# Pacing of the indirect row gathers on the GpSimd queue in the graph layers

A Trainium2 kernel in raw Bass, reviewed for correctness before it was run.

## The reference

~~~python
import numpy as np
import jax
import jax.numpy as jnp
def _softmax(x, axis=-1):
    return jax.nn.softmax(x, axis=axis)
def _gelu(x):
    return jax.nn.gelu(x, approximate=True)
def _silu(x):
    return jax.nn.silu(x)
def _sigmoid(x):
    return jax.nn.sigmoid(x)
def _layernorm(x, axis=-1, eps=1e-05):
    m = jnp.mean(x, axis=axis, keepdims=True)
    v = jnp.var(x, axis=axis, keepdims=True)
    return (x - m) / jnp.sqrt(v + eps)
def _scatter_add(tgt, idx, src, axis=0):
    return tgt.at[idx].add(src)
def _segment_sum(src, seg, n):
    return jax.ops.segment_sum(src, seg, n)
kernel_name = 'mk_gnn_ffn_d2_gnn_r8_2bf898'
def setup_inputs(seed: int=0):
    np.random.seed(seed)
    _w = jnp.asarray
    def _rec_inputs():
        import jax
        import jax.numpy as jnp
        _gk = jax.random.key(seed)
        x = -0.0003713 + 1 * jax.random.normal(jax.random.fold_in(_gk, 1), (6250, 256), jnp.float32)
        _s = jax.random.randint(jax.random.fold_in(_gk, 2), (50000,), 0, 6250, jnp.int32)
        _d = jax.random.randint(jax.random.fold_in(_gk, 3), (50000,), 0, 6250, jnp.int32)
        _loop = jnp.arange(6250, dtype=jnp.int32)
        src = jnp.concatenate([_s, _d, _loop])
        dst = jnp.concatenate([_d, _s, _loop])
        _o = jnp.argsort(dst, stable=True)
        src = src[_o]
        dst = dst[_o]
        edge_attr_3 = -1.09012e-05 + 0.99985 * jax.random.normal(jax.random.fold_in(_gk, 12), (106250, 3), jnp.float32)
        return (x, src, dst, edge_attr_3)
    x, src, dst, edge_attr_3 = _rec_inputs()
    def _L0_gnn_setup():
        import jax, jax.numpy as jnp
        import numpy as np
        N = 6250
        E = 50000
        IN = 256
        H = 8
        D = 32
        EF = 3
        key = jax.random.key(seed)
        ks = jax.random.split(key, 8)
        x = jax.random.normal(ks[0], (N, IN), dtype=jnp.float32)
        edge_index = jax.random.randint(ks[1], (2, E), 0, N, dtype=jnp.int64)
        edge_attr = jax.random.normal(ks[2], (E, EF), dtype=jnp.float32)
        W = jax.random.normal(ks[3], (H * D, IN), dtype=jnp.float32) * np.float32(np.sqrt(2.0 / (IN + H * D)))
        a_src = jax.random.normal(ks[4], (H, D), dtype=jnp.float32) * np.float32(np.sqrt(2.0 / (H + D)))
        a_dst = jax.random.normal(ks[5], (H, D), dtype=jnp.float32) * np.float32(np.sqrt(2.0 / (H + D)))
        edge_W = jax.random.normal(ks[6], (H * D, EF), dtype=jnp.float32) * np.float32(np.sqrt(2.0 / (EF + H * D)))
        edge_b = jnp.zeros((H * D,), dtype=jnp.float32)
        bias = jnp.zeros((H * D,), dtype=jnp.float32)
        return {'x': x, 'W': W, 'a_src': a_src, 'a_dst': a_dst, 'edge_W': edge_W, 'edge_b': edge_b, 'bias': bias, 'edge_attr': edge_attr, 'edge_index': edge_index}
    _L0_gnn_all = _L0_gnn_setup()
    _L0_gnn_in = {k: v for k, v in _L0_gnn_all.items() if k in ('W', 'a_src', 'a_dst', 'edge_W', 'edge_b', 'bias')}
    del _L0_gnn_all
    def _L0_ffn_setup():
        import jax, jax.numpy as jnp
        import numpy as np
        DIM = 256
        H = 8
        D = 64
        G = 64
        INNER = H * D
        SCALE = D ** (-0.5)
        key = jax.random.key(seed)
        ks = jax.random.split(key, 12)
        B, N = (4, 2048)
        x = jax.random.normal(ks[0], (B, N, DIM), dtype=jnp.float32)
        s = lambda fan_in: 1.0 / np.sqrt(fan_in)
        W_fx = jax.random.normal(ks[1], (DIM, INNER), dtype=jnp.float32) * s(DIM)
        b_fx = jnp.zeros((INNER,), dtype=jnp.float32)
        W_x = jax.random.normal(ks[2], (DIM, INNER), dtype=jnp.float32) * s(DIM)
        b_x = jnp.zeros((INNER,), dtype=jnp.float32)
        A = jax.random.normal(ks[3], (G, D), dtype=jnp.float32)
        Q, _ = jnp.linalg.qr(A.T)
        W_slice = Q[:, :G].astype(jnp.float32)
        b_slice = jnp.zeros((G,), dtype=jnp.float32)
        W_q = jax.random.normal(ks[4], (D, D), dtype=jnp.float32) * s(D)
        W_k = jax.random.normal(ks[5], (D, D), dtype=jnp.float32) * s(D)
        W_v = jax.random.normal(ks[6], (D, D), dtype=jnp.float32) * s(D)
        W_out = jax.random.normal(ks[7], (INNER, DIM), dtype=jnp.float32) * s(INNER)
        b_out = jnp.zeros((DIM,), dtype=jnp.float32)
        temperature = jnp.ones((1, H, 1, 1), dtype=jnp.float32) * 0.5
        return {'x': x, 'W_fx': W_fx, 'b_fx': b_fx, 'W_x': W_x, 'b_x': b_x, 'W_slice': W_slice, 'b_slice': b_slice, 'W_q': W_q, 'W_k': W_k, 'W_v': W_v, 'W_out': W_out, 'b_out': b_out, 'temperature': temperature}
    _L0_ffn_all = _L0_ffn_setup()
    _L0_ffn_in = {k: v for k, v in _L0_ffn_all.items() if k in ('W_fx', 'b_fx', 'W_x', 'b_x', 'W_slice', 'b_slice', 'W_q', 'W_k', 'W_v', 'W_out', 'b_out', 'temperature')}
    del _L0_ffn_all
    def _L1_gnn_setup():
        import jax, jax.numpy as jnp
        import numpy as np
        N_NODES = 6250
        N_EDGES = 100000
        DIM = 256
        NUM_HEADS = 8
        key = jax.random.key(seed)
        k_x, k_wu, k_bu, k_wv, k_src, k_dst = jax.random.split(key, 6)
        x = jax.random.normal(k_x, (N_NODES, DIM), dtype=jnp.float32)
        W_u = jax.random.normal(k_wu, (NUM_HEADS, DIM), dtype=jnp.float32) * (1.0 / np.sqrt(DIM))
        b_u = jax.random.normal(k_bu, (NUM_HEADS,), dtype=jnp.float32) * 0.01
        W_v = jax.random.normal(k_wv, (NUM_HEADS, DIM), dtype=jnp.float32) * (1.0 / np.sqrt(DIM))
        src = jax.random.randint(k_src, (N_EDGES,), 0, N_NODES, dtype=jnp.int32)
        dst = jax.random.randint(k_dst, (N_EDGES,), 0, N_NODES, dtype=jnp.int32)
        return {'x': x, 'W_u': W_u, 'b_u': b_u, 'W_v': W_v, 'src': src, 'dst': dst}
    _L1_gnn_all = _L1_gnn_setup()
    _L1_gnn_in = {k: v for k, v in _L1_gnn_all.items() if k in ('W_u', 'b_u', 'W_v')}
    del _L1_gnn_all
    def _L1_ffn_setup():
        import jax, jax.numpy as jnp
        import numpy as np
        TOP_K = 2
        LN_EPS = 1e-05
        key = jax.random.key(seed)
        ks = jax.random.split(key, 8)
        B, S, D, E, H = (16, 1024, 256, 8, 1024)
        x = jax.random.normal(ks[0], (B, S, D), dtype=jnp.float32)
        Wr = jax.random.normal(ks[1], (D, E), dtype=jnp.float32) * 0.1
        br = jnp.zeros((E,), dtype=jnp.float32)
        ln_g = jnp.ones((E, D), dtype=jnp.float32)
        ln_b = jnp.zeros((E, D), dtype=jnp.float32)
        W1 = jax.random.normal(ks[2], (E, D, H), dtype=jnp.float32) * (1.0 / np.sqrt(D))
        b1 = jnp.zeros((E, H), dtype=jnp.float32)
        W2 = jax.random.normal(ks[3], (E, H, D), dtype=jnp.float32) * (1.0 / np.sqrt(H))
        b2 = jnp.zeros((E, D), dtype=jnp.float32)
        return {'x': x, 'Wr': Wr, 'br': br, 'ln_g': ln_g, 'ln_b': ln_b, 'W1': W1, 'b1': b1, 'W2': W2, 'b2': b2}
    _L1_ffn_all = _L1_ffn_setup()
    _L1_ffn_in = {k: v for k, v in _L1_ffn_all.items() if k in ('Wr', 'br', 'ln_g', 'ln_b', 'W1', 'b1', 'W2', 'b2')}
    del _L1_ffn_all
    return {'x': x, 'src': src, 'dst': dst, 'edge_attr_3': edge_attr_3, 'L0_gnn_W': _L0_gnn_in['W'], 'L0_gnn_a_src': _L0_gnn_in['a_src'], 'L0_gnn_a_dst': _L0_gnn_in['a_dst'], 'L0_gnn_edge_W': _L0_gnn_in['edge_W'], 'L0_gnn_edge_b': _L0_gnn_in['edge_b'], 'L0_gnn_bias': _L0_gnn_in['bias'], 'L0_ffn_W_fx': _L0_ffn_in['W_fx'], 'L0_ffn_b_fx': _L0_ffn_in['b_fx'], 'L0_ffn_W_x': _L0_ffn_in['W_x'], 'L0_ffn_b_x': _L0_ffn_in['b_x'], 'L0_ffn_W_slice': _L0_ffn_in['W_slice'], 'L0_ffn_b_slice': _L0_ffn_in['b_slice'], 'L0_ffn_W_q': _L0_ffn_in['W_q'], 'L0_ffn_W_k': _L0_ffn_in['W_k'], 'L0_ffn_W_v': _L0_ffn_in['W_v'], 'L0_ffn_W_out': _L0_ffn_in['W_out'], 'L0_ffn_b_out': _L0_ffn_in['b_out'], 'L0_ffn_temperature': _L0_ffn_in['temperature'], 'L1_gnn_W_u': _L1_gnn_in['W_u'], 'L1_gnn_b_u': _L1_gnn_in['b_u'], 'L1_gnn_W_v': _L1_gnn_in['W_v'], 'L1_ffn_Wr': _L1_ffn_in['Wr'], 'L1_ffn_br': _L1_ffn_in['br'], 'L1_ffn_ln_g': _L1_ffn_in['ln_g'], 'L1_ffn_ln_b': _L1_ffn_in['ln_b'], 'L1_ffn_W1': _L1_ffn_in['W1'], 'L1_ffn_b1': _L1_ffn_in['b1'], 'L1_ffn_W2': _L1_ffn_in['W2'], 'L1_ffn_b2': _L1_ffn_in['b2']}
def reference(x, src, dst, edge_attr_3, L0_gnn_W, L0_gnn_a_src, L0_gnn_a_dst, L0_gnn_edge_W, L0_gnn_edge_b, L0_gnn_bias, L0_ffn_W_fx, L0_ffn_b_fx, L0_ffn_W_x, L0_ffn_b_x, L0_ffn_W_slice, L0_ffn_b_slice, L0_ffn_W_q, L0_ffn_W_k, L0_ffn_W_v, L0_ffn_W_out, L0_ffn_b_out, L0_ffn_temperature, L1_gnn_W_u, L1_gnn_b_u, L1_gnn_W_v, L1_ffn_Wr, L1_ffn_br, L1_ffn_ln_g, L1_ffn_ln_b, L1_ffn_W1, L1_ffn_b1, L1_ffn_W2, L1_ffn_b2):
    import jax
    import jax.numpy as jnp
    def _L0_gnn_ref(x, W, a_src, a_dst, edge_W, edge_b, bias, edge_attr, edge_index):
        import jax, jax.numpy as jnp
        import numpy as np
        N = 6250
        E = 50000
        IN = 256
        H = 8
        D = 32
        EF = 3
        n = x.shape[0]
        h = (x @ W.T).reshape(n, H, D)
        src, dst = (edge_index[0], edge_index[1])
        h_src = h[src]
        h_dst = h[dst]
        alpha = jnp.einsum('ehd,hd->eh', h_src, a_src) + jnp.einsum('ehd,hd->eh', h_dst, a_dst)
        enc = jax.nn.relu(edge_attr @ edge_W.T + edge_b).reshape(-1, H, D)
        alpha = alpha + jnp.sum(enc * h_dst, axis=-1)
        alpha = jnp.where(alpha >= 0, alpha, 0.2 * alpha)
        amax = jax.ops.segment_max(alpha, dst, num_segments=n)
        ex = jnp.exp(alpha - amax[dst])
        denom = jax.ops.segment_sum(ex, dst, num_segments=n)
        attn = ex / jnp.maximum(denom[dst], 1e-10)
        out = jax.ops.segment_sum(h_src * attn[..., None], dst, num_segments=n)
        return out.reshape(n, H * D) + bias
    def _L0_ffn_ref(x, W_fx, b_fx, W_x, b_x, W_slice, b_slice, W_q, W_k, W_v, W_out, b_out, temperature):
        import jax, jax.numpy as jnp
        import numpy as np
        DIM = 256
        H = 8
        D = 64
        G = 64
        INNER = H * D
        SCALE = D ** (-0.5)
        B, N, _ = x.shape
        fx_mid = (x @ W_fx + b_fx).reshape(B, N, H, D).transpose(0, 2, 1, 3)
        x_mid = (x @ W_x + b_x).reshape(B, N, H, D).transpose(0, 2, 1, 3)
        temp = jnp.clip(temperature, 0.1, 5.0)
        slice_weights = jax.nn.softmax((x_mid @ W_slice + b_slice) / temp, axis=-1)
        slice_norm = slice_weights.sum(axis=2)
        slice_token = jnp.einsum('bhnc,bhng->bhgc', fx_mid, slice_weights)
        slice_token = slice_token / (slice_norm[..., None] + 1e-05)
        q = slice_token @ W_q
        k = slice_token @ W_k
        v = slice_token @ W_v
        attn = jax.nn.softmax(jnp.einsum('bhgc,bhkc->bhgk', q, k) * SCALE, axis=-1)
        out_slice = jnp.einsum('bhgk,bhkc->bhgc', attn, v)
        out_x = jnp.einsum('bhgc,bhng->bhnc', out_slice, slice_weights)
        out_x = out_x.transpose(0, 2, 1, 3).reshape(B, N, INNER)
        return out_x @ W_out + b_out
    def _L1_gnn_ref(x, W_u, b_u, W_v, src, dst):
        import jax, jax.numpy as jnp
        import numpy as np
        N_NODES = 6250
        N_EDGES = 100000
        DIM = 256
        NUM_HEADS = 8
        n_nodes, dim = x.shape
        num_heads = W_u.shape[0]
        head_dim = dim // num_heads
        s_u = x @ W_u.T + b_u
        s_v = x @ W_v.T
        e = s_u[src] + s_v[dst]
        e = jnp.where(e >= 0, e, 0.2 * e)
        m = jax.ops.segment_max(e, dst, num_segments=n_nodes)
        e_exp = jnp.exp(e - m[dst])
        denom = jax.ops.segment_sum(e_exp, dst, num_segments=n_nodes)
        probs = e_exp / denom[dst]
        xh = x.reshape(n_nodes, head_dim, num_heads)
        msg = xh[src] * probs[:, None, :]
        out = jax.ops.segment_sum(msg, dst, num_segments=n_nodes)
        return out.reshape(n_nodes, dim)
    def _L1_ffn_ref(x, Wr, br, ln_g, ln_b, W1, b1, W2, b2):
        import jax, jax.numpy as jnp
        import numpy as np
        TOP_K = 2
        LN_EPS = 1e-05
        B, S, D = x.shape
        N = B * S
        xt = x.reshape(N, D)
        logits = xt @ Wr + br
        probs = jax.nn.softmax(logits, axis=-1)
        top_p, top_idx = jax.lax.top_k(probs, TOP_K)
        weights = top_p / top_p.sum(axis=-1, keepdims=True)
        mu = xt.mean(axis=-1, keepdims=True)
        var = ((xt - mu) ** 2).mean(axis=-1, keepdims=True)
        xn = (xt - mu) * jax.lax.rsqrt(var + LN_EPS)
        xe = xn[None, :, :] * ln_g[:, None, :] + ln_b[:, None, :]
        h = jax.nn.gelu(jnp.einsum('end,edh->enh', xe, W1) + b1[:, None, :], approximate=False)
        y = jnp.einsum('enh,ehd->end', h, W2) + b2[:, None, :]
        y_tok = jnp.transpose(y, (1, 0, 2))
        sel = jnp.take_along_axis(y_tok, top_idx[:, :, None], axis=1)
        out = (weights[:, :, None] * sel).sum(axis=1)
        return out.reshape(B, S, D)
    edge_index = jnp.stack([src, dst])
    x = x + _L0_gnn_ref(_layernorm(x, axis=-1), L0_gnn_W, L0_gnn_a_src, L0_gnn_a_dst, L0_gnn_edge_W, L0_gnn_edge_b, L0_gnn_bias, edge_attr_3, edge_index)
    x = x + _L0_ffn_ref(_layernorm(x, axis=-1)[None], L0_ffn_W_fx, L0_ffn_b_fx, L0_ffn_W_x, L0_ffn_b_x, L0_ffn_W_slice, L0_ffn_b_slice, L0_ffn_W_q, L0_ffn_W_k, L0_ffn_W_v, L0_ffn_W_out, L0_ffn_b_out, L0_ffn_temperature)[0]
    x = x + _L1_gnn_ref(_layernorm(x, axis=-1), L1_gnn_W_u, L1_gnn_b_u, L1_gnn_W_v, src, dst)
    x = x + _L1_ffn_ref(_layernorm(x, axis=-1)[None], L1_ffn_Wr, L1_ffn_br, L1_ffn_ln_g, L1_ffn_ln_b, L1_ffn_W1, L1_ffn_b1, L1_ffn_W2, L1_ffn_b2)[0]
    return x
_drawn_inputs = setup_inputs
def setup_inputs(seed=0):
    import zlib
    import numpy as np
    out = dict(_drawn_inputs(seed))
    spreads = {'L0_gnn_edge_b': (0.0, 0.1),
     'L0_gnn_bias': (0.0, 0.1),
     'L0_ffn_b_fx': (0.0, 0.1),
     'L0_ffn_b_x': (0.0, 0.452),
     'L0_ffn_b_slice': (0.0, 0.414),
     'L0_ffn_b_out': (0.0, 0.1),
     'L0_ffn_temperature': (0.5, 0.6),
     'L1_ffn_br': (0.0, 0.1),
     'L1_ffn_ln_g': (1.0, 0.2),
     'L1_ffn_ln_b': (0.0, 0.1),
     'L1_ffn_b1': (0.0, 0.1),
     'L1_ffn_b2': (0.0, 0.1)}
    factors = {'L0_ffn_W_slice': 3.607, 'L0_ffn_W_q': 8.0, 'L0_ffn_W_k': 8.0, 'L1_gnn_b_u': 39.74}
    for name, (base, spread) in spreads.items():
        noise = np.random.default_rng([zlib.crc32(name.encode()), seed]).standard_normal(out[name].shape)
        drawn = base * np.exp(spread * noise) if base else spread * noise
        out[name] = jnp.asarray(drawn.astype(out[name].dtype))
    for name, factor in factors.items():
        out[name] = (out[name] * factor).astype(out[name].dtype)
    return out
~~~

## The kernel before

This version passed the check below.

Parts that the change does not touch are left out, as marked.

~~~python
import numpy as np
import concourse.bass as bass
from concourse import mybir
from contextlib import ExitStack
F32 = mybir.dt.float32
BF16 = mybir.dt.bfloat16
I32 = mybir.dt.int32
ALU = mybir.AluOpType
ACT = mybir.ActivationFunctionType
AX = mybir.AxisListType.X
N = 6250
E = 106250
D = 256
H = 8
HD = D // H
P = 125
NT = N // P
EP = E // P
Q = 128
QT = -(-N // Q)
NPAD = QT * Q
QL = N - (QT - 1) * Q
C = 4
WIN = 8
CLOG, WLOG = 2, 3
REC = 4 * C
NB = 64
RW = D + 2 * H
RX = RW + D
CMAX = (E // C + 3 * QT + 6 * WIN) // 4 * 4
WMAX = (E // (WIN * C) + 2 * QT + 8) // 4 * 4
BIG = 1e30
LN_EPS = 1e-5
G = 64
FH = 8
X = 8
HID = 1024
MT = 106
LEAST = -(-2 * N // Q) // 2 * 2
KC = HID // 128
XW = D + 4
class Chain:
# ... lines 43 to 49 left out
    def wait(self, n=None):
        self.eng.wait_ge(self.sem, self.base + (self.n if n is None else n))
    def enter(self, i, k):
        self.outer, self.k, self.n0 = self.base, k, self.n
# ... lines 54 to 66 left out
class Mem:
# ... lines 68 to 74 left out
    def sb(self, name, shape, dt=F32):
        return self.stack.enter_context(self.nc.sbuf_tensor(name, shape, dt))
    def ps(self, name, shape, dt=F32):
        return self.stack.enter_context(self.nc.psum_tensor(name, shape, dt))
    def sem(self, name):
        self.sems.append(self.nc.alloc_semaphore(name))
        return self.sems[-1]
class Norm:
# ... lines 83 to 88 left out
    def statistics(self, eng, v, x):
        n = self.unroll
        with eng.Fori(0, self.nt // n) as u:
            for r in range(n):
                self.tile(v, n * u + r, x[:, bass.ds(n * u + r, 1), :])
# ... lines 94 to 107 left out
def sort_nodes(nc, K, ins, dr):
    with ExitStack() as stack:
        m = Mem(nc, stack)
        J, R, RB, W, GT, PG, B = 2, 10, 5, 10, 10, 5, 2
        EJ = EP // J
        OHW = NT * NB
        PF = P // 16 * 16
# ... lines 115 to 193 left out
        UR = 3
        cols = [(a, min(a + 8, NT)) for a in range(0, NT, 8)]
        lanes = (slice(0, PF), slice(PF, P))
        with nc.Block() as block:
# ... lines 198 to 275 left out
            def _(dve):
# ... lines 277 to 301 left out
                for t in range(half):
                    norm.tile(v, t, x[:, t:t + 1, :])
# ... lines 304 to 307 left out
                for t in range(half, NT):
                    norm.tile(v, t, x[:, t:t + 1, :])
# ... lines 310 to 389 left out
            def _(act):
# ... lines 391 to 408 left out
                def rows(u, r, early):
# ... lines 410 to 413 left out
                    s.activation(row[:, r % RB, :], pH[r % 2][:, 0:RW], ACT.Copy).then_inc(row_ok, 1)
                def group(u, first, last_group):
                    for r in range(W):
                        if r < W - 1 or not last_group:
                            normed(u, r + 1)
                        turned(u, r)
                        if r > 0:
                            rows(u, r - 1, first and r - 1 < RB)
                    rows(u, W - 1, False)
                normed(0, 0)
                paired(act, NT // W, group)
            @block.tensor
            def _(pe):
# ... lines 427 to 444 left out
                def product(t, b, early):
# ... lines 446 to 451 left out
                    last.then_inc(h_ok, 1)
                def group(u, first, last_group):
                    for r in range(W):
                        if r < W - 1 or not last_group:
                            turn(W * u + (r + 1), (r + 1) % 2)
                        product(W * u + r, r % 2, first and r < 2)
                def ranks():
                    pe.wait_ge(hot_ok, 1)
# ... lines 460 to 492 left out
def windows(nc, K, dr, m, dall):
    T = lambda n: m.sem("x_" + n)
    GT = 7
    GS = QT // GT
# ... lines 497 to 567 left out
            for g in range(GS):
                ts = slice(g * GT, (g + 1) * GT)
                if g:
                    dve.wait_ge(masked, g)
                ch.link(v.tensor_tensor(mk[:], over(K["iota64"][:, 0:WIN * C], 1, GT), over(K["deg"][:, ts], 2, WIN * C), ALU.is_ge))
                dve.wait_ge(win_in[g], 16 * GT)
                src = win[:, ts, :, 0]
                v.scalar_tensor_tensor(src, mk[:], float(N), src, ALU.mult, ALU.max).then_inc(masked, 1)
            dve.sem_inc(stored, 1)
            t0 = dve.value_load(K["wt"][0:1, QT + 1:QT + 2], min_val=0, max_val=QT - 1)
            with dve.Fori(0, QT - t0) as u:
                t = nc.s_assert_within(u + t0, 0, QT - 1)
                lo = dve.value_load(K["wt"][0:1, bass.ds(t, 1)], min_val=0, max_val=WMAX - 1)
                hi = dve.value_load(K["wt"][0:1, bass.ds(t + 1, 1)], min_val=1, max_val=WMAX)
                tc = bass.ds(t, 1)
                v.memset(kcur[:], float(WIN * C)).then_inc(kset, 1)
                with dve.Fori(lo, hi) as f:
                    dve.wait_ge(kset, u + 1)
                    dve.sem_inc(pace, 1)
                    dve.wait_ge(stored, f + 1)
                    dve.sem_inc(pace, 1)
                    xc = Chain(dve, xch, 6 * f)
                    xc.link(v.tensor_tensor(shift[:], kcur[:], K["cap"][:, tc], ALU.min))
                    v.tensor_scalar(midx[:], K["rp"][:, tc], shift[:], float(E - 1), ALU.add, ALU.min).then_inc(midx_ok, 1)
                    xc.link(v.tensor_tensor(left[:], K["deg"][:, tc], shift[:], ALU.subtract))
                    xc.link(v.tensor_scalar(mmk[:], K["iota64"][:, 0:WIN * C], left[:], float(N), ALU.is_ge, ALU.mult))
                    xc.link(v.scalar_tensor_tensor(mdest[:], shift[0:1, :], 1.0 / C, K["ct"][0:1, tc], ALU.mult, ALU.add))
                    xc.link(v.tensor_scalar(kcur[:], kcur[:], float(WIN * C), None, ALU.add))
                    dve.wait_ge(more_in, 16 * f + 16)
                    dve.sem_inc(pace, 1)
                    xc.link(v.tensor_tensor(more[:, :, 0], more[:, :, 0], mmk[:], ALU.max))
                    dve.sem_inc(more_ok, 1)
        @block.scalar
        def _(act):
            store(act, "act", range(GT // 2))
            act.sem_inc(all_put, 1)
        @block.sync
        def _(sp):
            at = lambda ap: sp.value_load(ap, min_val=0, max_val=CMAX - WIN)
            to = at(K["end"][:])
            sp.wait_ge(tail_ok, 1)
            sp.dma_start(to_slots(to), flat(tailw[:])).then_inc(tail_out, 16)
            store(sp, "sp", range(GT // 2, GT))
            sp.wait_ge(tail_out, 16)
            sp.wait_ge(all_put, 1)
            with sp.Fori(0, count(sp)) as f:
                sp.wait_ge(more_ok, f + 1)
                sp.sem_inc(pace, 1)
                to = at(mdest[:])
                sp.dma_start(to_slots(to), flat(more[:])).then_inc(more_out, 16)
                sp.wait_ge(more_out, 16 * f + 16)
                sp.sem_inc(stored, 1)
def graph(nc, K, ins, dr, layer):
    first_layer = layer == 0
    vscale = layer == 1
    rows_d, xk = dr[f"rows{layer}"], K["x"]
    L = f"g{layer}_"
    MW = D + H
    with ExitStack() as stack:
        m = Mem(nc, stack)
        if first_layer:
            dall = m.sb(L + "dall", [Q, QT, RX])
            with ExitStack() as s2:
                windows(nc, K, dr, Mem(nc, s2), dall)
        R = 4
        recs = m.sb(L + "recs", [Q, R, REC])
        rows = m.sb(L + "rows", [Q, R, C, RW])
        msg = m.sb(L + "msg", [Q, 2, C, MW])
        al = m.sb(L + "al", [Q, 2, (C + 1) * H])
        dd = m.sb(L + "dd", [Q, 2, (C + 1) * H])
        cs = m.sb(L + "cs", [Q, 2, H])
        accs = m.sb(L + "accs", [Q, MW])
        den = m.sb(L + "den", [Q, H])
        if not vscale:
            accf = m.sb(L + "accf", [Q, MW])
        pA = m.ps(L + "pA", [Q, 2, 512])
        pp = m.ps(L + "pp", [Q, 512])
        if first_layer:
            LW = HD + 2
            ew = m.sb(L + "ew", [128, C, D])
            prod = m.sb(L + "prod", [Q, 2, C * H, LW])
            recT = m.sb(L + "recT", [128, 2, Q])
            pE = m.ps(L + "pE", [Q, 2, C * D])
            pRT = m.ps(L + "pRT", [REC, 512])
        else:
            sdst = K["sdst"]
            fin = m.sb(L + "fin", [Q, D])
        S = lambda n: m.sem(L + n)
        rec_in = [S(f"rec_in{r}") for r in range(R)]; rows_in = [S(f"rows_in{r}") for r in range(R)]
        rows_ok = S("rows_ok"); w_in = S("w_in"); w_zero = S("w_zero"); pace = S("pace"); cch = S("cch"); fch = S("fch")
        recT_ps = S("recT_ps"); recT_ok = S("recT_ok"); enc_ok = S("enc_ok"); enc_free = S("enc_free"); lane_ok = S("lane_ok")
        dd_ok = S("dd_ok"); pp_ok = S("pp_ok"); cs_ok = S("cs_ok"); msg_ok = S("msg_ok"); acc_ok = S("acc_ok"); agg_ok = S("agg_ok"); x_ok = S("x_ok")
        row_of = lambda ap: ap.rearrange("p a h -> p (a h)")
        by_head = lambda ap: ap.rearrange("p (h w) -> p h w" if first_layer else "p (w h) -> p h w", h=H)
        by_chunk_head = lambda ap: ap.rearrange("p a c (h w) -> p (a c) h w" if first_layer else "p a c (w h) -> p (a c) h w", h=H)
        def bounds(eng, t):
            return (eng.value_load(K["ct"][0:1, bass.ds(t, 1)], min_val=0, max_val=CMAX - 2 * WIN),
                    eng.value_load(K["lt"][0:1, bass.ds(t, 1)], min_val=2, max_val=CMAX - WIN))
        def by_tile(eng, body, end):
            def tile(t, lo, last):
                body(t, lo, True, False, False)
                with eng.Fori(lo + 1, last) as i:
                    body(t, i, False, False, False)
                body(t, last, False, True, isinstance(t, int) and t == QT - 1)
                return last
            tile(0, 0, bounds(eng, 0)[1])
            with eng.Fori(1, QT - 1) as t:
                tile(t, *bounds(eng, t))
            end(tile(QT - 1, *bounds(eng, QT - 1)))
        with nc.Block() as block:
            @block.sync
            def _(sp):
                n2 = groups(sp, K)
                if first_layer:
                    sp.wait_ge(w_zero, 2)
                    for j in range(C):
                        sp.dma_start(ew[4 * j + 1:4 * j + 4, j, :], ins["L0_gnn_edge_WT"]).then_inc(w_in, 16)
                        sp.dma_start(ew[REC:REC + 1, j, :], ins["L0_gnn_edge_b"].unsqueeze(0)).then_inc(w_in, 16)
                def load(u, r):
                    sp.dma_start(recs[:, r, :], dr["slots"][:, bass.ds(4 * u + r, 1), :].rearrange("q a c -> q (a c)").bitcast(F32)).then_inc(rec_in[r], 16)
                def relay(u, r):
                    sp.wait_ge(rows_in[r], 16 * C * (u + 1))
                    sp.sem_inc(rows_ok, 1)
                for r in range(R):
                    load(0, r)
                with sp.Fori(0, n2 + (2 if first_layer else 1)) as u:
                    for r in range(R):
                        relay(u, r)
                        if first_layer:
                            sp.wait_ge(recT_ps, 4 * u + (r + 1))
                            sp.sem_inc(pace, 1)
                        load(u + 1, r)
                if first_layer:
                    for r in range(R):
                        sp.wait_ge(rec_in[r], 16 * (n2 + 3))
                        sp.sem_inc(pace, 1)
                else:
                    for r in range(R):
                        relay(n2 + 1, r)
            @block.gpsimd
            def _(pool):
                n2 = groups(pool, K)
                def gather(u, first):
                    for r in range(R):
                        pool.wait_ge(rec_in[r], 16 * u + 16)
                        pool.sem_inc(pace, 1)
                        if not first:
                            pool.wait_ge(msg_ok, 4 * (u - 1) + (r + 1))
                            pool.sem_inc(pace, 1)
                        for j in range(C):
                            pool.indirect_dma_start(out=rows[:, r, j, :], out_offset=None, in_=rows_d,
                                                    in_offset=bass.IndirectOffsetOnAxis(ap=recs[:, r, 4 * j:4 * j + 1].bitcast(I32), axis=0)
                                                    ).then_inc(rows_in[r], 16)
                gather(0, True)
                with pool.Fori(1, n2 + 2) as u:
                    gather(u, False)
            @block.tensor
            def _(pe):
                t_ = nc.tensor
                n2 = groups(pe, K)
                def transpose(u, r):
                    first = isinstance(u, int) and u == 0 and r == 0
                    u, r = u + r // R, r % R
                    pe.wait_ge(rec_in[r], 16 * u + 16)
                    if not first:
                        pe.sem_inc(pace, 1)
                        pe.wait_ge(recT_ok, 4 * u + r)
                    t_.transpose(pRT[:, 0:Q], recs[:, r, :], K["ident"][:]).then_inc(recT_ps, 1)
                def encode(i, b, early):
                    pe.wait_ge(recT_ok, i + 1)
                    if not early:
                        pe.sem_inc(pace, 1)
                        pe.wait_ge(enc_free, i - 1)
                    for c in range(0, C * D, 512):
                        last = t_.matmul(pE[:, b, c:c + 512], recT[:, b, :], ew[:].rearrange("p c d -> p (c d)")[:, c:c + 512], start=True, stop=True)
                    last.then_inc(enc_ok, 1)
                def aggregate(i, b):
                    pe.wait_ge(msg_ok, i + 1)
                    pe.sem_inc(pace, 1)
                    for j in range(C):
                        t_.matmul(pA[:, b, 0:MW], K["ident"][:], msg[:, b, j, :], start=(j == 0), stop=False)
                    pe.wait_ge(acc_ok, i + 1)
                    t_.matmul(pA[:, b, 0:MW], K["ident"][:], accs[:], start=False, stop=True).then_inc(agg_ok, 1)
                def group(u, first):
                    for r in range(R):
                        i = 4 * u + r
                        if first_layer:
                            encode(i + 2, r % 2, False)
                            transpose(u, r + 3)
                        if not (first and r == 0):
                            aggregate(i - 1, (r - 1) % 2)
                pe.wait_ge(w_zero, 3)
                t_.matmul(pA[:, 1, 0:MW], K["ident"][:], accs[:], start=True, stop=True).then_inc(agg_ok, 1)
                if first_layer:
                    pe.wait_ge(w_in, 32 * C)
                    transpose(0, 0)
                    transpose(0, 1)
                    encode(0, 0, True)
                    transpose(0, 2)
                    encode(1, 1, True)
                peeled(pe, n2 + 2, group)
                aggregate(4 * n2 + 7, 1)
            @block.scalar
            def _(act):
                s = nc.scalar
                def record(i, b):
                    act.wait_ge(recT_ps, i + 1)
                    act.sem_inc(pace, 1)
                    s.activation(row_of(recT[0:REC, b, :]) if not isinstance(b, int) else recT[0:REC, b, :], pRT[:, 0:Q], ACT.Copy).then_inc(recT_ok, 1)
                def lanes(t, i):
                    act.wait_ge(rows_ok, i + 1)
                    act.sem_inc(pace, 1)
                    to = prod[:, bass.ds(i % 2, 1), :, :].rearrange("p a (c h) w -> p (a c) h w", h=H)
                    s.activation(to[:, :, :, HD], rows[:, bass.ds(i % R, 1), :, D:D + H].rearrange("p a c w -> p (a c) w"), ACT.Copy)
                    s.activation(to[:, :, :, HD + 1], over(row_of(dall[:, bass.ds(t, 1), D + H:RW]), 1, C), ACT.Copy).then_inc(lane_ok, 1)
                def body(t, i, opens, closes, ends):
                    b2 = bass.ds(i % 2, 1)
                    if first_layer and not ends:
                        lanes(t + 1 if closes else t, i + 1)
                    act.wait_ge(dd_ok, i + 1)
                    act.sem_inc(pace, 1)
                    if vscale and not (isinstance(i, int) and i == 0):
                        act.wait_ge(agg_ok, i)
                        act.sem_inc(pace, 1)
                    d_ = row_of(dd[:, b2, :])
                    s.activation(by_chunk_head(msg[:, b2, :, :])[:, :, :, HD], d_[:, 0:C * H].rearrange("p (c h) -> p c h", h=H), ACT.Exp)
                    if vscale and opens:
                        s.activation(row_of(cs[:, b2, :]), d_[:, 0:H], ACT.Copy, scale=0.0)
                    elif vscale:
                        s.activation(row_of(cs[:, b2, :]), d_[:, C * H:], ACT.Exp)
                    s.activation(pp[:, 0:C * H], d_[:, 0:C * H], ACT.Exp).then_inc(pp_ok, 1)
                    if first_layer:
                        record(i + 3, bass.ds((i + 1) % 2, 1))
                    if vscale:
                        return
                    act.wait_ge(agg_ok, i + 1)
                    act.sem_inc(pace, 1)
                    of, to = row_of(pA[:, bass.ds((i + 1) % 2, 1), 0:MW]), accs[:]
                    if opens:
                        s.activation(accf[:], of, ACT.Copy).then_inc(cs_ok, 1)
                        s.activation(to, of, ACT.Copy, scale=0.0).then_inc(acc_ok, 1)
                    else:
                        s.activation(cs[:, 0, :], d_[:, C * H:], ACT.Exp).then_inc(cs_ok, 1)
                        act.wait_ge(cs_ok, i + 1)
                        act.sem_inc(pace, 1)
                        of, to = by_head(of), by_head(to)
                        for h in range(H):
                            last = s.activation(to[:, h, :], of[:, h, :], ACT.Copy, scale=cs[:, 0, h:h + 1])
                        last.then_inc(acc_ok, 1)
                if first_layer:
                    act.wait_ge(w_zero, 3)
                    record(0, 0)
                    record(1, 1)
                    record(2, 0)
                    lanes(0, 0)
                by_tile(act, body, lambda n: None)
            @block.vector
            def _(dve):
                v = nc.vector
                NL = 3
                v.memset(al[:], 0.0).then_inc(w_zero, 1)
                if first_layer:
                    v.memset(recT[:], 1.0)
                    v.memset(ew[:], 0.0).then_inc(w_zero, 1)
                v.memset(accs[:], 0.0).then_inc(w_zero, 1 if first_layer else 2)
                dve.wait_ge(w_zero, 3)
                heads = lambda ap: ap.rearrange("p (c h) -> p c h", h=H)
                def products(t, i):
                    dve.wait_ge(enc_ok, i + 1)
                    dve.sem_inc(pace, 1)
                    b2 = bass.ds(i % 2, 1)
                    to = prod[:, b2, :, 0:HD].rearrange("p a (c h) w -> p (a c) h w", h=H)
                    v.scalar_tensor_tensor(to, row_of(pE[:, b2, :]).rearrange("p (c h w) -> p c h w", c=C, h=H), 0.0,
                                           over(by_head(row_of(dall[:, bass.ds(t, 1), 0:D])), 1, C), ALU.max, ALU.mult).then_inc(enc_free, 1)
                def messages(i):
                    b2, b4 = bass.ds(i % 2, 1), bass.ds(i % R, 1)
                    dve.wait_ge(pp_ok, i + 1)
                    dve.sem_inc(pace, 1)
                    if first_layer:
                        to, of, by = by_chunk_head(msg[:, b2, :, :])[:, :, :, 0:HD], by_chunk_head(rows[:, b4, :, 0:D]), over(heads(pp[:, 0:C * H]), 3, HD)
                    else:
                        chans = lambda ap: ap.rearrange("p a c (w h) -> p (a c) w h", h=H)
                        to, of, by = chans(msg[:, b2, :, 0:D]), chans(rows[:, b4, :, 0:D]), over(heads(pp[:, 0:C * H]), 2, HD)
                    v.tensor_tensor(to, of, by, ALU.mult).then_inc(msg_ok, 1)
                def rescale(i):
                    dve.wait_ge(agg_ok, i + 1)
                    dve.sem_inc(pace, 1)
                    of = by_head(row_of(pA[:, bass.ds((i + 1) % 2, 1), 0:MW]))
                    v.tensor_tensor(by_head(accs[:]), of, over(row_of(cs[:, bass.ds(i % 2, 1), :]), 2, HD + 1), ALU.mult).then_inc(acc_ok, 1)
                def finish(t, got):
                    fc = Chain(dve, fch, (2 if first_layer else 3) * t)
                    fc.link(v.tensor_scalar(den[:], by_head(got)[:, :, HD], 1e-10, None, ALU.max))
                    fc.link(v.reciprocal(den[:], den[:]))
                    if first_layer:
                        to = row_of(dall[:, bass.ds(t, 1), 0:D])
                        v.tensor_tensor(by_head(to), by_head(got)[:, :, 0:HD], over(den[:], 2, HD), ALU.mult)
                    else:
                        fc.link(v.tensor_tensor(heads(fin[:]), heads(got[:, 0:D]), over(den[:], 1, HD), ALU.mult))
                        to = row_of(xk[:, bass.ds(t, 1), :])
                        v.tensor_tensor(to, to, fin[:], ALU.add).then_inc(x_ok, 1)
                def body(t, i, opens, closes, ends):
# ... lines 869 to 874 left out
                    if first_layer:
# ... lines 876 to 879 left out
                        ch.link(v.reduce_sum(sc, prod[:, b2, :, :].rearrange("p a g w -> p (a g) w"), axis=AX), wait=False)
                    else:
                        dve.wait_ge(rows_ok, i + 1)
                        dve.sem_inc(pace, 1)
# ... lines 884 to 886 left out
                    ch.link(v.scalar_tensor_tensor(sc, sc, 0.2, sc, ALU.mult, ALU.max))
                    n = C if opens else C + 1
                    ch.link(v.reduce_max(mnb, alb[:, 0:n * H].rearrange("p (c h) -> p h c", h=H), axis=AX))
                    v.tensor_tensor(heads(row_of(dd[:, b2, :])[:, 0:n * H]), heads(alb[:, 0:n * H]), over(mnb, 1, n), ALU.subtract).then_inc(dd_ok, 1)
# ... lines 891 to 897 left out
                    if first_layer and not ends:
                        products(t + 1 if closes else t, i + 1)
                    messages(i)
                    if vscale and opens and not start:
# ... lines 902 to 924 left out
def slice_ffn(nc, K, ins, dr):
    with ExitStack() as stack:
        m = Mem(nc, stack)
        INNER = FH * G
        NU = QT // 2
# ... lines 930 to 942 left out
        with ExitStack() as s2:
            m2 = Mem(nc, s2)
            T = lambda n: m2.sem("f0_" + n)
# ... lines 946 to 1006 left out
        with ExitStack() as s2:
            m2 = Mem(nc, s2)
            T = lambda n: m2.sem("f1_" + n)
            XB, W = 6, 6
# ... lines 1011 to 1023 left out
            with nc.Block() as block:
                @block.tensor
                def _(pe):
# ... lines 1027 to 1035 left out
                    def logits(u, r, early):
# ... lines 1037 to 1042 left out
                        last.then_inc(lg_ok, 1)
                    def group(u, first, last_group):
                        for r in range(W + 1 if last_group else W):
                            if r + 3 <= W or not last_group:
                                turn(u, r + 3)
                            if r + 2 <= W or not last_group:
                                logits(u, r + 2, False)
                            pe.wait_ge(sw_ok, W * u + (r + 1))
                            ends = last_group and r == W
                            q = QL if ends else Q
                            for k in range(4):
                                t_.matmul(pTok[k][:, 0:D + 1], sw[0:q, r % 2, k * 128:(k + 1) * 128], xn[0:q, r % XB, :],
                                          start=first and r == 0, stop=ends, skip_group_check=True)
                            if not (first and r == 0):
                                pe.wait_ge(swT_ok, W * u + r)
                            for k in range(4):
# ... lines 1059 to 1067 left out
                def _(act):
# ... lines 1069 to 1084 left out
                    def exponentials(u, r):
                        act.wait_ge(sub_ok, W * u + (r + 1))
                        s.activation(lg[:, r % 2, :], lg[:, r % 2, :], ACT.Exp).then_inc(exp_ok, 1)
                    def group(u, first, last_group):
                        for r in range(W + 1 if last_group else W):
                            if r + 3 <= W or not last_group:
                                turned(u, r + 3)
                            if r + 4 <= W or not last_group:
                                normed(u, r + 4, first and r + 4 < XB)
                            if not (first and r == 0):
                                keep(u, r - 1)
                            if r + 1 <= W or not last_group:
                                exponentials(u, r + 1)
                    act.wait_ge(one, 1)
# ... lines 1099 to 1106 left out
                def _(dve):
# ... lines 1108 to 1120 left out
                    def back(u, r, early):
# ... lines 1122 to 1130 left out
                        v.tensor_tensor(g3(sw[:, b, :]), g3(lg[:, b, :]), over(den[:, b, :], 2, G), ALU.mult).then_inc(sw_ok, 1)
                    def group(u, first, last_group):
                        for r in range(W + 1 if last_group else W):
                            if r + 1 <= W or not last_group:
                                front(u, r + 1, first and r + 1 < 2)
                            back(u, r, first and r < 2)
                    front(0, 0, True)
                    paired(dve, QT // W, group)
# ... lines 1139 to 1141 left out
        with ExitStack() as s2:
            m2 = Mem(nc, s2)
            T = lambda n: m2.sem("f2_" + n)
# ... lines 1145 to 1248 left out
        with ExitStack() as s2:
            m2 = Mem(nc, s2)
            T = lambda n: m2.sem("f3_" + n)
# ... lines 1252 to 1254 left out
            RB, PB, GT, LAG = 8, 4, 7, 10
# ... lines 1256 to 1263 left out
            with nc.Block() as block:
# ... lines 1265 to 1271 left out
                def _(pool):
                    nc.gpsimd.memset(bu[:], 0.0).then_inc(init, 1)
                    for t in range(QT):
                        q = QL if t == QT - 1 else Q
                        pool.wait_ge(row_ok, t + 1)
                        pool.indirect_dma_start(out=dr["rows1"], out_offset=bass.IndirectOffsetOnAxis(ap=K["pt"][0:q, t, 0:1], axis=0),
                                                in_=row[0:q, t % RB, :], in_offset=None).then_inc(row_out[t % RB], 16)
                    for j in range(RB):
                        pool.wait_ge(row_out[j], 16 * (QT // RB + (1 if j < QT % RB else 0)))
                @block.tensor
                def _(pe):
# ... lines 1283 to 1339 left out
                def _(dve):
                    v = nc.vector
                    ch = Chain(dve, vch)
                    def update(t):
# ... lines 1344 to 1346 left out
                        norm.tile(v, t, x1[:, t:t + 1, :]).then_inc(tile_ok, 1)
# ... lines 1348 to 1365 left out
def experts(nc, K, ins, dr, out):
    with ExitStack() as stack:
        m = Mem(nc, stack)
        NU = QT // 2
# ... lines 1370 to 1379 left out
        with ExitStack() as s2:
            m2 = Mem(nc, s2)
            T = lambda n: m2.sem("e0_" + n)
# ... lines 1383 to 1386 left out
            GT = 7
# ... lines 1388 to 1416 left out
            B = 4
# ... lines 1418 to 1435 left out
            with nc.Block() as block:
# ... lines 1437 to 1454 left out
                def _(pe):
# ... lines 1456 to 1462 left out
                    def product(t, b, early):
# ... lines 1464 to 1469 left out
                        last.then_inc(g_ok, 1)
                    def group(u, first, last_group):
                        for b in range(3 if last_group else 2):
                            if b < 2 or not last_group:
                                turn(2 * u + (b + 1), (b + 1) % 2)
                            product(2 * u + b, b % 2, first)
                    turn(0, 0)
                    paired(pe, NU, group)
                    pe.wait_ge(both_ok, 1)
                    full = both[:, 0:QT - 1, :].rearrange("p t e -> p (t e)")
                    F = (QT - 1) * X
# ... lines 1481 to 1484 left out
                    for t in range(QT):
                        q = QL if t == QT - 1 else Q
                        for k in range(2):
                            s = 2 * t + k
# ... lines 1489 to 1491 left out
                def _(act):
# ... lines 1493 to 1501 left out
                    def turned(t, b, early):
# ... lines 1503 to 1506 left out
                        s.activation(xtT[:, b, :, :], pT[b][:, :, 0:Q], ACT.Copy).then_inc(xtT_ok, 1)
                    def group(u, first, last_group):
                        for b in range(3 if last_group else 2):
                            if b < 2 or not last_group:
                                normed(2 * u + (b + 1), (b + 1) % 2)
                            turned(2 * u + b, b % 2, first)
                    normed(0, 0)
                    paired(act, NU, group)
# ... lines 1515 to 1523 left out
                def _(dve):
# ... lines 1525 to 1532 left out
                    def logits(t, b):
                        dve.wait_ge(xt_ok, t + 1)
                        norm2.tile(v, t, xt[:, bass.ds(t, 1), :])
# ... lines 1536 to 1612 left out
                def _(pool):
# ... lines 1614 to 1621 left out
                    for t in range(QT):
                        q = QL if t == QT - 1 else Q
                        pool.indirect_dma_start(out=out, out_offset=bass.IndirectOffsetOnAxis(ap=K["pt"][0:q, t, 0:1], axis=0),
                                                in_=x3[0:q, t, :], in_offset=None).then_inc(x_out, 16)
                    pool.wait_ge(x_out, 16 * QT)
        with ExitStack() as s2:
            m2 = Mem(nc, s2)
            T = lambda n: m2.sem("e1_" + n)
# ... lines 1630 to 1641 left out
            HK = KC // 2
# ... lines 1643 to 1656 left out
            with nc.Block() as block:
                @block.sync
                def _(sp):
# ... lines 1660 to 1663 left out
                    for b in range(2):
                        weights(0, b)
                    def step(u, first):
                        for b in range(2):
                            sp.wait_ge(h_ok, 4 * u + 2 * (b + 1))
# ... lines 1669 to 1672 left out
                def _(pool):
                    n = last_pair(pool)
                    def load(u, b):
# ... lines 1676 to 1684 left out
                        pool.indirect_dma_start(out=xs[:, b, :], out_offset=None, in_=dr["tok"],
                                                in_offset=bass.IndirectOffsetOnAxis(ap=at[b][:, 0:1], axis=0)).then_inc(x_in[b], 16)
                    def add(u, first, left):
                        for b in range(2):
                            t = 2 * u + b
# ... lines 1690 to 1692 left out
                            pool.sem_inc(pace, 1)
                            if not (first and b == 0):
                                pool.wait_ge(y_out, 16 * t)
                                pool.sem_inc(pace, 1)
# ... lines 1697 to 1709 left out
                def _(pe):
# ... lines 1711 to 1735 left out
                    def outputs(t, b, e):
# ... lines 1737 to 1744 left out
                        last.then_inc(y_ok, 1)
                    def group(u, first, last_group):
                        for b in range(2):
                            t = 2 * u + b
                            if b == 0 or not last_group:
                                hidden(u + b, 1 - b)
                            if not last_group:
# ... lines 1752 to 1758 left out
                def _(act):
# ... lines 1760 to 1770 left out
                    def units(t, b):
# ... lines 1772 to 1775 left out
                        for c in range(2):
# ... lines 1777 to 1780 left out
                            last.then_inc(g_ok, 1)
                    def group(u, first, last_group):
                        for b in range(2):
                            t = 2 * u + b
                            if not last_group:
                                affine(t + 2, b)
                            if b == 0 or not last_group:
                                units(t + 1, 1 - b)
                    affine(0, 0)
# ... lines 1790 to 1793 left out
                def _(dve):
                    v = nc.vector
                    dve.wait_ge(b_in, 16)
                    def keep(u, b):
# ... lines 1798 to 1808 left out
                        v.tensor_copy(at[b][:], lst[:, bass.ds(t + 2, 1)]).then_inc(at_ok, 1)
                    def group(u, first, last_group):
                        for b in range(2):
                            t = 2 * u + b
                            e = expert(dve, t)
                            dve.wait_ge(y_ok, t + 1)
                            if not first:
                                dve.sem_inc(pace, 1)
                                dve.wait_ge(y_out, 16 * (t - 1))
# ... lines 1818 to 1831 left out
def layouts(inputs):
    T = np.ascontiguousarray
# ... lines 1834 to 1840 left out
def program(nc, ins, out):
    with ExitStack() as stack:
        m = Mem(nc, stack)
        K = {"ident": m.sb("k_ident", [128, 128]), "tri": m.sb("k_tri", [128, 128]), "ones": m.sb("k_ones", [128, 128]),
# ... lines 1845 to 1847 left out
        def scratch(name, shape, dt=F32):
            return nc.dram_tensor(name, shape, dt, kind="Internal").ap()
# ... lines 1850 to 1860 left out
_INS = ["x", "src", "dst", "edge_attr_3", "L0_gnn_W", "L0_gnn_a_src", "L0_gnn_a_dst", "L0_gnn_edge_b", "L0_gnn_bias",
# ... lines 1862 to 1864 left out
def kernel(**inputs):
# ... lines 1866 to 1871 left out
    for name, a in given.items():
        arrays[f"in_{name}"] = a
        aps[name] = nc.dram_tensor(f"in_{name}", a.shape, mybir.dt.from_np(a.dtype), kind="ExternalInput").ap()
    out = nc.dram_tensor("out_0", (N, D), F32, kind="ExternalOutput").ap()
# ... lines 1876 to 1879 left out
~~~

## The change

The change bounds how many indirect row gathers the GpSimd queue has outstanding in `graph`. Before each gather the engine waits for the gather issued three places earlier, counted across chunk slots and loop trips, so that about three run at once. The wait uses the existing `rows_in` semaphores, with a target worked out from the slot, the column and the trip. Consumers of the rows keep their full-count wait.

~~~diff
--- before.py
+++ after.py
@@ -714,8 +714,14 @@
                         if not first:
                             pool.wait_ge(msg_ok, 4 * (u - 1) + (r + 1))
                             pool.sem_inc(pace, 1)
                         for j in range(C):
+                            started = 3
+                            pr, pj = (r, j - started) if j >= started else ((r - 1) % R, j + C - started)
+                            pu = u if j >= started or r > 0 else u - 1
+                            if not (first and r == 0 and j < started):
+                                pool.wait_ge(rows_in[pr], 16 * C * pu + 16 * (pj + 1))
+                                pool.sem_inc(pace, 1)
                             pool.indirect_dma_start(out=rows[:, r, j, :], out_offset=None, in_=rows_d,
                                                     in_offset=bass.IndirectOffsetOnAxis(ap=recs[:, r, 4 * j:4 * j + 1].bitcast(I32), axis=0)
                                                     ).then_inc(rows_in[r], 16)
                 gather(0, True)
~~~

## The check

The check is the build for the chip, then a run in the instruction-level simulator with its race detector on. The run must end, and the outputs must be finite and agree with the reference within bounds. The ways it can end:

A. it passes
B. a data race: two accesses to the same memory (SBUF, PSUM or DRAM) that nothing orders, a PSUM bank conflict among them
C. a semaphore race: a wait that different increments can meet, or an increment or clear that is not ordered with a wait and can change what the wait sees
D. deadlock or hang: instructions wait on each other for ever, whether the build finds the cycle, the simulator stops, or the run times out
E. NaN or inf turns up in an output or on the way
F. wrong values: finite, but they differ from the reference by more than the check allows
G. a read of memory that was never written or still holds another tile's data, or an access out of bounds
H. the build refuses the kernel: no space, an operand or instruction that the hardware rules do not allow, or a check of the builder such as low-precision accumulation
I. the chip stops the program with an error

## The review, before the run

**Index arithmetic.** Take the gather (r, j) as issue number 4r + j. With `started = 3`, j = 3 gives `pr = r`, `pj = 0`. For j < 3 it gives `pr = (r - 1) % R`, `pj = j + 1`, which is 4(r - 1) + j + 1 = 4r + j - 3. For r = 0, j < 3 the slot is 3 and `pu = u - 1`, and the first trip skips these three. The predecessor is always the one three places back, and no negative trip is used.

**Deadlock.** Every target counts gathers that the same engine has already issued. (u, 0, 0) waits for `rows_in[3] >= 64(u-1) + 32`, and all four gathers of slot 3 in trip u - 1 were issued before it. None of them depends on a later Pool instruction. `rec_in` and `msg_ok` are waited on as before. The waits can always be met.

**Row buffers.** `rows[:, r, j, :]` is written by the gather and read by Vector, and in the first layer also by Scalar. Reuse is ordered by `pool.wait_ge(msg_ok, 4 * (u - 1) + (r + 1))`, which is unchanged. The readers go through `sp.wait_ge(rows_in[r], 16 * C * (u + 1))` and `rows_ok`. That target needs all four gathers of the trip. Trip u + 1 cannot add to the count early, because its `rec_in` load is issued only after the relay. Data ordering is intact.

**Record buffers.** `recs[:, r, :]` is reloaded only after the full count of gathers that use it as an index, and in the first layer after `recT_ps` too. This is safe.

**The new waits on `rows_in`.** These deserve the least trust. Four gathers of one slot share one semaphore, and the new targets lie inside the group of four.
- Take u = 0, r = 0, j = 3. Gathers j = 0, 1 and 2 are issued with no wait between them, all with `.then_inc(rows_in[r], 16)`. The wait is `rows_in[0] >= 16`, while up to 48 counts are pending.
- Nothing orders the completion of those three. Gather 1 or 2 can supply the 16, or a mix of partial completions can. The wait then does not mean that gather 0 has landed.
- At r = 1, j = 0 the target is `rows_in[0] >= 32`, and gathers 1, 2 and 3 of slot 0 may all be pending. At j = 1 the target is 48, with 2 and 3 possibly pending. At j = 2 the target is 64, which is the full count and therefore sound.
- So three of every four new waits can be met by different increments, in every trip of both layers.

The Trainium skill's page "DMA: Bandwidth & Descriptors" says a DMA's 16 counts come from engines that finish independently, and that gathers on the same queue are not ordered in completion. It warns of two in-flight DMAs sharing one semaphore and asks for one semaphore per in-flight slot. The old code kept to full-group targets: `16 * C * (u + 1)` here, `win_in[g], 16 * GT` in `windows`, and `row_out[t % RB]` per slot elsewhere.

No data depends on the ambiguous waits, because they only pace issue. The numbers would therefore come out right, and a detector that looks only at memory would be silent. A detector that also checks which increments can meet a wait should object at the first `rows_in[0] >= 16`. A depth of one would have been sound, since only one gather would then be pending.

**Other points.** The `pace` increment after each new wait follows the file's pattern, and `pace` is never waited on. There are no new tiles, banks, shapes or dtypes, and no numerics change. Affine wait targets in a loop variable are already used. The added register expressions carry a slight build risk. If the simulator treats the queue's completions as strictly ordered, the version passes.

Chances: A 0.20, B 0.04, C 0.69, D 0.03, E 0.005, F 0.01, G 0.005, H 0.015, I 0.005.

Forecast: C

## The result

The version failed with a semaphore race.

~~~text
SemaphoreRace: Pool (I-3978) waits for semaphore $104 g0_rows_in0 >= 16, which can be met by Pool (I-3970) (incremented it to 16) and also by Pool (I-3976) (incremented it to 48): on hardware the wait may pass after either.
~~~

## The repair

A later version passed the same check. Against the failing version:

~~~diff
--- before.py
+++ after.py
@@ -709,23 +709,21 @@
                 n2 = groups(pool, K)
                 def gather(u, first):
                     for r in range(R):
                         pool.wait_ge(rec_in[r], 16 * u + 16)
                         pool.sem_inc(pace, 1)
                         if not first:
                             pool.wait_ge(msg_ok, 4 * (u - 1) + (r + 1))
                             pool.sem_inc(pace, 1)
                         for j in range(C):
-                            started = 3
-                            pr, pj = (r, j - started) if j >= started else ((r - 1) % R, j + C - started)
-                            pu = u if j >= started or r > 0 else u - 1
-                            if not (first and r == 0 and j < started):
-                                pool.wait_ge(rows_in[pr], 16 * C * pu + 16 * (pj + 1))
+                            if j == 1 and not (first and r == 0):
+                                pr, pu = (r - 1) % R, (u if r > 0 else u - 1)
+                                pool.wait_ge(rows_in[pr], 16 * C * (pu + 1))
                                 pool.sem_inc(pace, 1)
                             pool.indirect_dma_start(out=rows[:, r, j, :], out_offset=None, in_=rows_d,
                                                     in_offset=bass.IndirectOffsetOnAxis(ap=recs[:, r, 4 * j:4 * j + 1].bitcast(I32), axis=0)
                                                     ).then_inc(rows_in[r], 16)
                 gather(0, True)
                 with pool.Fori(1, n2 + 2) as u:
                     gather(u, False)
             @block.tensor
             def _(pe):
~~~

## Why

**The fault.** `rows_in[r]` is one semaphore for the four gathers of slot r. Each of them adds 16 through `.then_inc(rows_in[r], 16)`, so a trip is worth 64. The change adds

`pool.wait_ge(rows_in[pr], 16 * C * pu + 16 * (pj + 1))`

whose targets 16, 32 and 48 (plus 64 per trip) lie inside that group. Each is meant to say "gather `pj` has landed". The count cannot say that while a later gather of the same slot is also in flight.

**How the message comes about.** A target of exactly 16 needs `pu = 0` and `pj = 0`. `pj = 0` occurs only at `j = 3`, because for smaller j `pj = j + 1`. With `j = 3`, `pr = r`, so on `rows_in[0]` this is the first trip, r = 0, j = 3.

Before that wait Pool has issued gathers j = 0, 1 and 2 of slot 0. The condition `not (first and r == 0 and j < started)` skips the wait for all three. Their increments bring the semaphore to 16, 32 and 48.

The tool names the one that "incremented it to 16" (I-3970), the first, and the one that "incremented it to 48" (I-3976), the third. The wait is I-3978. No instruction forces the first gather to finish before the third, so either can meet the wait.

**The other targets.** By the same count 32 and 48 are ambiguous, since later gathers of that slot are already issued when Pool waits. The target 64 at `j = 2` is not: it needs all four, and none of the next trip has been issued. The tool stopped at the first wait, so this is shown by arithmetic, not by a run.

**The repair.** Two lines in it matter, and the first carries the cure:
- `pool.wait_ge(rows_in[pr], 16 * C * (pu + 1))` waits only for the full count of the previous slot, so no partial target remains.
- `if j == 1 and not (first and r == 0):` leaves one such wait per slot, and none for slot 0 of the first trip.

At that point all four gathers of slot `pr` in trip `pu` have been issued and none of trip `pu + 1`. Only all four together can reach the value. This is a cure, not a way to quiet the checker: the wait now proves what it claims. The later version passed the same check.

The choice `j == 1` is about depth rather than the race. When Pool waits, at most five gathers are outstanding, four of the previous slot and gather 0 of this one. The failing version aimed at three. The same full target at another j would be equally unambiguous (not run). The `pace` increment is kept and plays no part in the race.

**Not settled.** The tool does not list the middle gather (to 32), and the runs do not say why. Nothing shows whether the bound on gathers in flight was needed for speed or for some limit, nor whether five serves that purpose as well as three.

## On a chip

The Trainium skill's page "DMA: Bandwidth & Descriptors" says a DMA's sixteen counts come from engines that finish independently and that DMAs in flight on one semaphore can fill each other's count, so on a chip the wait could pass before gather 0 has landed. By the code only the pacing would suffer: the rows are read after `relay` has waited for the full `16 * C * (u + 1)`, so no wrong value follows. Whether a looser bound on gathers in flight does harm there is not shown.

## The review in hindsight

The review was right, and it named the wait the tool then reported: "Take u = 0, r = 0, j = 3", target 16 with up to 48 counts pending. The deciding step was to count the issued but unconfirmed increments on the semaphore at the moment of the wait, rather than only checking that the target could be reached. It then kept apart two questions, whether data depend on the wait (no) and whether the wait has a single meaning (no), and so chose C rather than B or A.

It also called the 64 target sound, and that is the target the repair keeps.

One small inaccuracy: "three of every four new waits" in "every trip" does not fit the first trip. There the three waits of r = 0, j < 3 are skipped, and 10 of the 13 waits are ambiguous. This does not affect the forecast.

## What to carry to other kernels

When a change adds a wait on a DMA semaphore that several DMAs share, add up every increment that any engine may have issued on it by then. Unless something else orders those transfers, a target that does not need all of them can be met by the wrong transfer. Wait for the full group, and check that no later transfer can add to the count before that wait passes unless something orders it after the group, or give each transfer in flight its own semaphore. This holds also for waits that only pace issue: the check refused this one although no data depend on it.
